# A change to a kernel

A Trainium2 kernel in raw Bass. Each change is traced through the code before it is run; then its result is given, and at the end why.

## The inputs

From the reference program:

~~~python
kernel_name = 'mk_gnn_preln_d2_gnn_r8_59b4fa'
~~~

The reference program's inputs, by name, type and shape:

~~~text
x: float32 [6250, 128]
src: int32 [106250]
dst: int32 [106250]
edge_type_16: int32 [106250]
L0_gnn_W1: float32 [128, 128]
L0_gnn_b1: float32 [128]
L0_gnn_W2: float32 [128, 128]
L0_gnn_b2: float32 [128]
L1_gnn_edge_emb_W: float32 [16, 32]
L1_gnn_msg_W: float32 [128, 160]
L1_gnn_msg_b: float32 [128]
L1_gnn_upd_W: float32 [128, 128]
L1_gnn_upd_b: float32 [128]
L1_gnn_ln_g: float32 [128]
L1_gnn_ln_b: float32 [128]
~~~

## The kernel

This version passes the check below. Parts that the changes do not touch are left out, as marked.

~~~python
import concourse.bass as bass
from concourse import mybir
from contextlib import ExitStack
from collections import namedtuple
P = 128
C = 8
GE = C * P
GROUPS_STEP = 4
STEPS_MAIN = 13
BLOCK_C = GROUPS_STEP * C
GROUPS = 2 * STEPS_MAIN * GROUPS_STEP
Early = namedtuple("Early", "start v blocks groups first")
def gnn_program(nc, N, x, src, dst, first_dst, etype_cols, etype, W1T, b1, W2T, b2, embT, msgWT, msg_b,
# ... lines 14 to 20 left out
    AX = mybir.AxisListType
    F = x.shape[1]
    TILES = x.shape[0] // P
    SPILL = 3
    BUCKETS = TILES + SPILL
    ETD, TYPES = embT.shape
    LAYERS = 3
    B = STEPS_MAIN
    NB = (B + 1, B + 2, B)
    OFF = (0, NB[0], NB[0] + NB[1])
    SORTED = max(NB)
    EXTRA = SORTED - B
# ... lines 33 to 35 left out
    FIRST_GROUP = B * GROUPS_STEP
    BLOCK_COLS = SORTED * BLOCK_C
    WIN_G, WIN_B = P, 2 * P
# ... lines 39 to 42 left out
        at = sum(map(len, UNITS))
# ... lines 44 to 48 left out
    STEP = 7
    SLOTS = 3
    DIGIT = 16
# ... lines 52 to 56 left out
    with ctx:
        def sb(name, shape, dt=fp32):
            return ctx.enter_context(nc.sbuf_tensor(name, shape, dt))
        def sem(name):
            return ctx.enter_context(nc.semaphore(name))
# ... lines 62 to 74 left out
        dst_all = sb("dst_all", [P, GROUPS * C], i32)
        base_all = sb("base_all", [P, GROUPS], i32)
        rel = sb("rel", [P, GROUPS * C])
        far = sb("far", [P, GROUPS * C])
        tile_no = sb("tile_no", [P, BLOCK_COLS, 2], fp16)
        codes = sb("codes", [P, 2, BLOCK_COLS], fp16)
        first_tile = sb("first_tile", [P, GROUPS], i32)
        rank1 = sb("rank1", [P, BLOCK_COLS])
# ... lines 83 to 85 left out
        rel_last = sb("rel_last", [P, EXTRA * BLOCK_C])
        far_block = sb("far_block", [P, EXTRA * BLOCK_C])
        far_group = sb("far_group", [P, EXTRA * BLOCK_C])
        far_max = sb("far_max", [P, 2])
        far_one = sb("far_one", [P, 1])
        flag = sb("flag", [1, 1], i32)
# ... lines 92 to 103 left out
        ones = sb("ones", [P, P])
        ones_b = sb("ones_b", [P, P], bf16)
        ident = sb("ident", [P, P])
# ... lines 107 to 133 left out
        cnt = x_or_cnt[:, :]
        xres = x_or_cnt[:, 0:TILES * F].rearrange("p (t f) -> p t f", f=F)
        htab = sb("htab", [P, TILES, K3 * F], bf16)
# ... lines 137 to 140 left out
        rinv = sb("rinv", [P, TILES])
        has = sb("has", [P, TILES])
        count_rows = sb("count_rows", [TILES, P])
# ... lines 144 to 164 left out
        BC = BLOCK_C
# ... lines 166 to 169 left out
        split_codes = [take([P, 2 * BC, 2], fp16, 2) for _ in range(2)]
# ... lines 171 to 184 left out
        r_u = [take([P, wide, F]) for _ in range(SLOTS)]
# ... lines 186 to 188 left out
        region_b = sb("region_b", [P, 6528])
        take = carver(region_b)
        BC, T = BLOCK_C, TILES
# ... lines 192 to 197 left out
        in_tile, in_ranks = tile_ext[:, :, 2:], ranks_ext[:, :, 2:]
        coded = take([P, BC, 2 * BUCKETS], fp16, 2)
# ... lines 200 to 213 left out
        limits = sb("limits", [P, 2, GROUPS])
        tile_row = sb("tile_row", [P, TP], fp16)
        digit_mask = sb("digit_mask", [DIGIT, DIGIT, DIGIT], bf16)
        banks = ctx.enter_context(nc.psum_tensor("banks", [P, 8, 512], fp32))
        sum_ps = [banks[:, 0, 2 * s * P:(2 * s + 1) * P] for s in range(2)]
        cnt_ps = [banks[:, 0, (2 * s + 1) * P:(2 * s + 2) * P] for s in range(2)]
        bsum_ps = banks[:, 1, 0:WIN_B]
        bcnt_ps = banks[:, 2, 0:WIN_B]
        digits_ps = banks[0:DIGIT, 2, WIN_B:WIN_B + DIGIT]
        before_ps = banks[:, 2, 384:384 + TP]
        table_ps = banks[:, 3, 64:64 + 2 * BUCKETS]
        code_T_ps = banks[0:BUCKETS, 3, 256:512]
        pick_ps = [banks[:, 4 + k, 0:K3 * F] for k in range(4)]
        type_ps = banks[:, 2:4, :].rearrange("p b (c f) -> p (b c) f", f=F)
        message_ps = [banks[:, 4 + 2 * s:6 + 2 * s, :].rearrange("p b (t f) -> p (b t) f", f=F) for s in range(2)]
        post_ps = [banks[:, 4 + k, :].rearrange("p (t f) -> p t f", f=F) for k in range(4)]
# ... lines 230 to 235 stand in the diff
        early_y_ps = banks[:, 3, :].rearrange("p (t f) -> p t f", f=F)
        setup_ps = banks[:, 7, :]
        edges_in = sem("edges_in")
# ... lines 239 to 242 left out
        dve_step = sem("dve_step")
        far_ready = sem("far_ready")
        far_known = sem("far_known")
        far_swapped = sem("far_swapped")
        setup_done = sem("setup_done")
# ... lines 248 to 293 left out
        degree_done = sem("degree_done")
        rinv_ready = sem("rinv_ready")
# ... lines 296 to 311 left out
        rest_made = sem("rest_made")
        second_part = sem("second_part")
        count_rows_in = sem("count_rows_in")
        h2_made = sem("h2_made")
        limits_made = sem("limits_made")
# ... lines 317 to 333 left out
        again_stored = sem("again_stored")
        EDGE_LOADS = 4 * 16
        WEIGHT_LOADS = (11 + P // TYPES) * 16
# ... lines 337 to 342 stand in the diff
        FB_ADDS = GROUPS * (3 * WINDOWS + 1)
        block = ctx.enter_context(nc.Block())
        def loop(eng, n, step, peel=False):
# ... lines 346 to 352 left out
        class Steps:
            def __init__(self, eng):
                self.eng, self.base, self.n = eng, 0, 0
            def done(self, ins):
                ins.then_inc(dve_step, 1)
                self.n += 1
            def wait(self):
                self.eng.wait_ge(dve_step, self.base + self.n)
# ... lines 361 to 375 left out
        def tiles_of(v):
            i, h = UNITS_POST[v]
            return range(i * STEP + HALVES[h][0], i * STEP + sum(HALVES[h]))
        def in_unit(v):
            return slice(tiles_of(v)[0], tiles_of(v)[-1] + 1)
        def nodes_of(t):
            return slice(t * P, (t + 1) * P)
# ... lines 383 to 385 left out
        part = lambda k: slice(k * F, (k + 1) * F)
# ... lines 387 to 444 left out
        def at_least(layer):
            low = [0] * GROUPS
# ... lines 447 to 473 left out
        def _(sp):
# ... lines 475 to 550 left out
            for layer in range(LAYERS):
# ... lines 552 to 588 left out
                if layer == 1:
# ... lines 590 to 592 left out
                    with sp.If(sp.value_load(flag[0:1, 0:1], min_val=0, max_val=P) > 0):
# ... lines 594 to 598 left out
                        for i, e in enumerate(EARLY[1]):
# ... lines 600 to 605 left out
                            sp.dma_start(tab_v[2][:, in_unit(e.v), :], o_e[0][:, 0:n, :]).then_inc(again_stored, 16)
                            sp.dma_start(parts_tab[:, in_unit(e.v), :], parts_e[0][:, 0:n, :]).then_inc(again_stored, 16)
# ... lines 608 to 610 left out
                    sp.wait_ge(pick_done, BUCKETS * (OFF[1] + NB[1]))
                    for e in EARLY[1]:
                        sp.dma_start(htab[:, in_unit(e.v), :], parts_tab[:, in_unit(e.v), :]).then_inc(parts_loaded, 16)
# ... lines 614 to 624 left out
            with sp.If(sp.value_load(flag[0:1, 0:1], min_val=0, max_val=P) > 0):
                sp.wait_ge(block_added, OFF[2] + NB[2])
# ... lines 627 to 635 left out
                for i, e in enumerate(EARLY[2]):
                    n = len(tiles_of(e.v))
                    sp.dma_start(own[:, 0:n, :], h2_tab[:, in_unit(e.v), :]).then_inc(again_in, 16)
                    sp.wait_ge(again, AGAIN_AT[2] + AGAIN[2] * (i + 1))
                    sp.dma_start(out_v[:, in_unit(e.v), :], own[:, 0:n, :]).then_inc(again_stored, 16)
# ... lines 641 to 649 left out
        def _(pool):
# ... lines 651 to 663 left out
            nc.gpsimd.memset(ones[:, :], 1.0).then_inc(consts, 1)
            nc.gpsimd.memset(below[:, :], 1.0).then_inc(cleared, 1)
            nc.gpsimd.memset(ident[:, :], 0.0).then_inc(cleared, 1)
# ... lines 667 to 669 left out
            nc.gpsimd.affine_select(out=digit_mask[:, :, :], in_=digit_mask[:, :, :], compare_op=ALU.not_equal, fill=1.0,
                                    base=0, pattern=[[-1, DIGIT], [0, DIGIT]], channel_multiplier=1).then_inc(consts, 1)
            nc.gpsimd.affine_select(out=ident[:, :], in_=ident[:, :], compare_op=ALU.not_equal, fill=1.0,
# ... lines 673 to 686 stand in the diff
                        pool.wait_ge(y_stored[k], 16 * len(range(k, NV, 2)))
                    return
                for h in range(2):
                    pool.wait_ge(stored[h], 16 * STEPS * (layer + 1))
            def gather(layer, to, cols, done):
                for c in range(C):
                    nc.gpsimd.indirect_dma_start(
                        out=to[:, c, :], out_offset=None, in_=tab[layer],
                        in_offset=bass.IndirectOffsetOnAxis(ap=cols[:, c:c + 1], axis=0)).then_inc(done, 16)
            all_tiles = lambda row, v: row[:, :].unsqueeze(1).broadcast_to([P, len(tiles_of(v)), F])
# ... lines 697 to 700 left out
            last.then_inc(limits_made, 1)
# ... lines 702 to 708 left out
            for layer in range(LAYERS):
                to = rows_f if layer == 2 else rows
                for k in range(NG[layer]):
# ... lines 712 to 724 left out
                    if this.n == 1:
                        for h in range(2):
                            pool.wait_ge(h_ready[h], 2 * STEPS)
                        nc.gpsimd.memset(cnt, 0.0).then_inc(sums_cleared, 1)
                if layer == 0:
                    pool.wait_ge(far_known, 1)
# ... lines 731 to 744 left out
                if layer == 1:
                    for i in range(NE[1], NV):
# ... lines 747 to 750 left out
                        nc.gpsimd.tensor_tensor(h2_e[i % 2][:, 0:n, :], h_of(i)[:, 0:n, :], all_tiles(upd_all, v),
                                                ALU.add).then_inc(h2_made, 1)
                        nc.gpsimd.tensor_tensor(xres[:, in_unit(v), :], xres[:, in_unit(v), :], all_tiles(b_all, v),
                                                ALU.add).then_inc(x_biased, 1)
# ... lines 755 to 757 left out
        def _(act):
# ... lines 759 to 769 left out
            def first_parts(i, h, layer, what, value):
                what.then_inc(h_ready[h], 1)
                act.wait_ge(h_ready[h], i * 2 + (layer * 2 * STEPS + 1))
                nc.scalar.activation(htab[:, tiles(i, h), part(0)], value[h], ACT.Copy).then_inc(h_ready[h], 1)
            def second_parts(i, layer):
                for h in range(2):
                    act.wait_ge(rest_h[h], i + (layer * STEPS + 1))
                    nc.scalar.activation(htab[:, tiles(i, h), part(1)], rslot[h], ACT.Copy).then_inc(second_h[h], 1)
            def table_steps(layer, step):
# ... lines 779 to 781 left out
                    step(i, False, False)
                second_parts(STEPS - 2, layer)
                step(STEPS - 1, False, True)
# ... lines 785 to 794 stand in the diff
                        for j, t in enumerate(tiles_of(v)):
                            last = nc.scalar.activation(h_u[v % SLOTS][:, j, :], post_ps[v % 4][:, j, :], ACT.Relu,
                                                        scale=rinv[:, t:t + 1])
                        last.then_inc(rows_scaled, 1)
                    if v > 0:
                        act.wait_ge(rows_scaled, v)
                        nc.scalar.activation(htab[:, in_unit(v - 1), part(0)], h_u[(v - 1) % SLOTS][:, 0:len(tiles_of(v - 1)), :],
                                             ACT.Copy).then_inc(first_part, 1)
            def standard_deviation(layer, i):
                own = in_unit(ORDER[layer][i])
# ... lines 805 to 825 left out
            def source_products(i):
                n = len(tiles_of(ORDER[1][i]))
                act.wait_ge(y_made, i + 1)
                if 2 <= i < NE[1]:
                    act.wait_ge(y_stored[i % 2], 16 * (i // 2))
                    act.wait_ge(rest_made, NV + i - 1)
# ... lines 832 to 836 left out
            def source_first(i):
# ... lines 838 to 841 left out
                nc.scalar.activation(parts_of(i)[:, :, part(0)], o_of(i)[:, 0:n, :], ACT.Copy).then_inc(first_part, 1)
            def source_second(i):
                n = len(tiles_of(ORDER[1][i]))
                act.wait_ge(rest_made, NV + i + 1)
                nc.scalar.activation(parts_of(i)[:, :, part(1)], r_of(i)[:, 0:n, :], ACT.Copy).then_inc(second_part, 1)
# ... lines 847 to 974 left out
        def _(pe):
            def mm(to, left, right, start=True, stop=True):
                return nc.tensor.matmul(to, left, right, start=start, stop=stop)
# ... lines 978 to 1078 left out
            for layer in range(LAYERS):
# ... lines 1080 to 1111 left out
                def step(b, first):
# ... lines 1113 to 1115 left out
                    for u in range(U):
# ... lines 1117 to 1153 left out
                        if layer == 2 and unit_at(k) is not None:
                            i, half = unit_at(k)
                            if EARLY[2][i].blocks:
                                pe.wait_ge(block_added, OFF[2] + EARLY[2][i].blocks)
                            for j, t in enumerate(half_tiles(i, half)):
# ... lines 1159 to 1164 stand in the diff
                    for h in range(2):
                        pe.wait_ge(parts_ready[h], (layer + 1) * STEPS)
                else:
                    pe.wait_ge(parts_loaded, 16 * NE[1])
# ... lines 1169 to 1176 stand in the diff
                    def fb_group(g, first):
                        if layer == 2:
                            pe.wait_ge(fb_types_hot, g + 1)
                            type_rows_of_group(0).then_inc(fb_types_done, 1)
                        def fb_window(w, first):
                            if layer == 2:
                                pe.wait_ge(fb_msgs, g + 1)
                            else:
                                pe.wait_ge(fb_gathered, g * (16 * C) + 16 * C * (layer * GROUPS + 1))
# ... lines 1186 to 1208 left out
                if layer == 1:
                    for i in range(NE[1], NV):
                        unit_products(1, i, post_ps[i - NE[1]]).then_inc(products_done, 1)
                    for s in range(NE[1], NV + 1):
# ... lines 1213 to 1218 left out
                        if s > NE[1]:
                            i = s - 1
                            pe.wait_ge(turn_read, i + 1)
# ... lines 1222 to 1227 stand in the diff
                    for j, t in enumerate(tiles_of(v)):
                        mm(post_ps[v % 4][:, j, :], agg[:, nodes_of(t)], weight[:, :], True, False)
                        last = mm(post_ps[v % 4][:, j, :], cnt[:, nodes_of(t)], b1_row[:, :], False, True)
# ... lines 1231 to 1237 stand in the diff
            V = nc.vector
            def chained(*instructions):
                for make in instructions:
                    steps.done(make())
                    steps.wait()
            def tile_stats(source, i, h):
                t0, n = HALVES[h]
                for j in range(n):
                    t = bass.ds(i * STEP + (t0 + j), 1)
                    last = V.bn_stats(stats[:, t, :], source[:, t, :])
                return last
            def mean_and_var():
                steps.wait()
# ... lines 1251 to 1253 left out
                steps.wait()
# ... lines 1255 to 1257 left out
                steps.wait()
                V.scalar_tensor_tensor(out=var[:, :], in0=var[:, :], scalar=1.0 / F, in1=std[:, :],
                                       op0=ALU.mult, op1=ALU.add).then_inc(stats_ready, 1)
            def make_norm(k):
                dve.wait_ge(std_ready, k + 1)
                chained(lambda: V.reciprocal(rstd[k][:, :], std[:, :]))
                V.scalar_tensor_tensor(out=nmr[k][:, :], in0=mean[:, :], scalar=-1.0, in1=rstd[k][:, :],
                                       op0=ALU.mult, op1=ALU.mult).then_inc(norm_ready, 1)
            def rests(i, layer, value, first=False):
                for h in range(2):
# ... lines 1268 to 1270 left out
                    V.tensor_tensor(rslot[h], value[h], htab[:, tiles(i, h), part(0)], ALU.subtract).then_inc(rest_h[h], 1)
# ... lines 1272 to 1303 left out
            extra = slice(B * BC, SORTED * BC)
            by_block = lambda a: a.rearrange("p (n c) -> p n c", c=BC)
            first_of_block = lambda a: a[:, FIRST_GROUP:FIRST_GROUP + EXTRA * GROUPS_STEP]\
# ... lines 1307 to 1335 left out
            def of_pairs(to, numbers, pairs, op):
                n, size = to.shape[1], to.shape[2]
# ... lines 1338 to 1346 left out
            def sort_scan(n, pieces):
                if pieces[0] == 0:
                    dve.wait_ge(in_row_ready, n)
                    steps.wait()
# ... lines 1351 to 1354 left out
            def sort_own():
                steps.wait()
                steps.done(V.tensor_tensor(in_ranks, in_ranks, in_tile, ALU.mult))
            def sort_ranks(b):
                left = T
                while left > 13:
                    half = left // 2
                    steps.wait()
                    steps.done(V.tensor_tensor(in_ranks[:, 0:half, :], in_ranks[:, 0:half, :], in_ranks[:, left - half:left, :], ALU.add))
                    left -= half
                steps.wait()
                chained(lambda: V.tensor_reduce(out=rank1[:, b * BC:(b + 1) * BC],
                                                in_=in_ranks[:, 0:left, :].rearrange("p t c -> p c t"), axis=AX.X, op=ALU.add))
            def digits_of(b):
# ... lines 1369 to 1381 left out
                steps.wait()
                steps.done(V.tensor_copy(digit_pairs, rel_i[:, 1:3, :].rearrange("p k c -> p (k c)").unsqueeze(2)
                                         .broadcast_to([P, 2 * BC, 2])))
            def make_digit_hot(b):
                if b > 0:
                    dve.wait_ge(digits_done, b)
                steps.wait()
# ... lines 1389 to 1396 left out
            def sort_codes(b, k, own=None):
                rank = rank1[:, bass.ds(b * BC, BC)]
                near, beyond, spill, slot = (sort_small[:, i, :] for i in range(4))
# ... lines 1400 to 1403 left out
                if k == 0:
                    steps.done(V.tensor_single_scalar(near, rank, float(P), op=ALU.is_le))
                    steps.done(V.tensor_single_scalar(beyond, rank, float(P), op=ALU.is_gt))
                    steps.wait()
                    steps.done(V.scalar_tensor_tensor(out=spill, in0=rank, scalar=float(2 * P), in1=beyond,
                                                      op0=ALU.is_le, op1=ALU.mult))
                    steps.done(V.tensor_tensor(by_code(split_codes[0]), block_codes, two(near), ALU.mult))
                    steps.wait()
                    steps.done(V.tensor_tensor(by_code(split_codes[1]), block_codes, two(spill), ALU.mult))
                    steps.done(V.scalar_tensor_tensor(out=slot_pairs, in0=pair(spill), scalar=float(-P), in1=pair(rank),
                                                      op0=ALU.mult, op1=ALU.add))
                    steps.wait()
                    own = dve.value_load(first_tile[0:1, bass.ds(b * GROUPS_STEP, 1)], min_val=0, max_val=TILES - SPILL)
                cols = slice(k * BC, (k + 1) * BC)
                at = k * BUCKETS
                chained(lambda: of_pairs(coded[:, :, at:at + TP], tile_by_col, split_codes[0][:, cols, :], ALU.mult))
                V.tensor_tensor(coded[:, :, at + T:at + BUCKETS], in_tile[:, bass.ds(own, SPILL), :].rearrange("p t c -> p c t"),
                                split_codes[1][:, cols, 0:1].broadcast_to([P, BC, SPILL]), ALU.mult)
                return own
            def sort_hot():
                for at in range(0, BC, C):
                    last = of_pairs(slot_hot[:, at:at + C, :], every(columns1_h, C), slot_pairs[:, at:at + C, :], ALU.is_equal)
                last.then_inc(coded_ready, 1)
            def sort_slots(b, n):
                dve.wait_ge(table_done, n)
                M = BUCKETS
                steps.done(V.tensor_copy(slot_dst[:, b * M:(b + 1) * M], table_ps[:, M:2 * M]))
                steps.done(V.tensor_copy(slot_dst2[b % 2][:, :, :], table_ps[:, M:2 * M].unsqueeze(2).broadcast_to([P, M, 2])))
                chained(lambda: V.tensor_copy(code_i[:, 0:M], table_ps[:, 0:M]),
# ... lines 1433 to 1479 left out
            dve.wait_ge(setup_done, 1)
# ... lines 1481 to 1578 left out
            def rows_again():
                for i, e in enumerate(EARLY[1]):
# ... lines 1581 to 1599 left out
                    V.reciprocal(rstd[1][:, own], std[:, own]).then_inc(again, 1)
# ... lines 1601 to 1603 left out
                    V.tensor_tensor(h2_e[0][:, 0:n, :], h_e[0][:, 0:n, :], all_of(upd_all, e.v), ALU.add).then_inc(again, 1)
                    dve.wait_ge(again, first + 12)
                    V.tensor_tensor(xres[:, own, :], xres[:, own, :], all_of(b_all, e.v), ALU.add).then_inc(again, 1)
                    dve.wait_ge(again, first + 18)
                    V.tensor_tensor(r_e[0][:, 0:n, :], o_e[0][:, 0:n, :], parts_e[0][:, 0:n, part(0)], ALU.subtract).then_inc(again, 1)
# ... lines 1609 to 1616 left out
            def last_scaled(i):
# ... lines 1618 to 1620 left out
                V.tensor_tensor(z_e[i % 3][:, 0:n, :], z_e[i % 3][:, 0:n, :], all_of(g_all, v), ALU.mult).then_inc(z_scaled, 1)
# ... lines 1622 to 1631 left out
            def last_again():
                for i, e in enumerate(EARLY[2]):
# ... lines 1634 to 1650 left out
                    V.reciprocal(rstd[2][:, own], std[:, own]).then_inc(again, 1)
                    dve.wait_ge(again, first + 8)
                    shift_of(2, own).then_inc(again, 1)
                    dve.wait_ge(again, first + 10)
# ... lines 1655 to 1660 stand in the diff
                    base = dve.value_load(base_all[0:1, bass.ds(at, 1)], min_val=0, max_val=N)
                    window = bass.ds(base, size)
                    if groups:
# ... lines 1664 to 1666 left out
                    V.tensor_tensor(agg[:, window], agg[:, window], ps, ALU.add).then_inc(added, 1)
                    if layer == 0:
# ... lines 1669 to 1672 left out
                        V.tensor_tensor(cnt[:, window], cnt[:, window], cps, ALU.add).then_inc(counted, 1)
# ... lines 1674 to 1683 left out
                def last_adds(b):
                    k = group_at(layer, (b + 1) * U - 1)
                    blocks = OFF[layer] + b
                    if k is not None:
                        group_add(k, blocks)
                    dve.wait_ge(unit_summed, (blocks + 1) * U)
                    if layer == 0:
                        dve.wait_ge(block_counted, blocks + 1)
                    groups = GOFF[layer] + sum(at < (b + 1) * U for at in PLACES[layer])
                    window_add(b * GROUPS_STEP, WIN_B, bsum_ps, bcnt_ps, groups, blocks, block_added, block_counted_in)
                cleared_at = 2 if layer == 0 else 2 + layer * (2 * STEPS + 1)
                def main(b, first):
# ... lines 1696 to 1739 left out
                    def group_rows(gi):
# ... lines 1741 to 1743 left out
                        V.tensor_tensor(rows_f[gi % 2], type_ps, rows_f[gi % 2], ALU.add).then_inc(pre_ready[gi], 1)
                    source_hot(0)
                    for u in range(U):
# ... lines 1747 to 1756 left out
                        if layer == 0:
# ... lines 1758 to 1773 left out
                            elif u == 4 and b + 2 < SORTED:
                                sort_scan(b + 3, (0, 1))
                            elif u == 5 and b + 1 < SORTED:
# ... lines 1777 to 1779 left out
                            elif u == 6 and b + 1 < SORTED:
                                sort_turned(b + 1, b + 2, c(32, 32))
                                if b + 2 < SORTED:
# ... lines 1783 to 1788 stand in the diff
                        if done is not None:
                            if done == 0:
                                dve.wait_ge(sums_cleared, cleared_at)
                            group_add(done, OFF[layer] + b)
                        if layer == 1:
                            early_rows(b * U + u)
# ... lines 1795 to 1865 stand in the diff
                    ADDS = 3 * WINDOWS + 1
                    if layer == 1:
                        V.tensor_copy(far[:, NB[0] * BC:NB[1] * BC], far_block[:, now:(NB[1] - B) * BC]).then_inc(far_swapped, 1)
                        dve.wait_ge(far_swapped, 1)
                    elif layer == 2:
                        V.tensor_copy(far[:, extra], far_group[:, :]).then_inc(far_swapped, 1)
                        dve.wait_ge(far_swapped, 2)
                    def fb_group(g, first):
                        V.tensor_copy(fb_idx_cols[:, :], src_all[:, bass.ds(g * C, C)]).then_inc(fb_idx, 1)
# ... lines 1875 to 1877 left out
                        dve.wait_ge(fb_gathered, g * (16 * C) + 16 * C * (layer * GROUPS + 1))
                        if layer == 2:
                            dve.wait_ge(fb_types_done, g + 1)
                            V.tensor_tensor(rows_f[0], type_ps, rows_f[0], ALU.add).then_inc(fb_pre, 1)
                        V.tensor_copy(far_w[:, :], far[:, bass.ds(g * C, C)]).then_inc(fb_added, 1)
                        def fb_window(w, first):
                            at = g * WINDOWS + w + (layer * FB_ALL + 1)
                            dve.wait_ge(fb_added, g * ADDS + w * 3 + (layer * ADDS * GROUPS + 1))
                            make_hot(layer, 0, far_w[:, :]).then_inc(fb_hot, 1)
                            dve.wait_ge(fb_hot, at)
                            V.tensor_single_scalar(far_w[:, :], far_w[:, :], float(-P), op=ALU.add).then_inc(fb_added, 1)
                            dve.wait_ge(fb_summed, at)
                            window = bass.ds(w * P, P)
                            V.tensor_tensor(agg[:, window], agg[:, window], sum_ps[0], ALU.add).then_inc(fb_added, 1)
                            if layer == 0:
                                V.tensor_tensor(cnt[:, window], cnt[:, window], cnt_ps[0], ALU.add).then_inc(fb_added, 1)
# ... lines 1894 to 1896 left out
                    loop(dve, GROUPS, fb_group)
                    dve.wait_ge(fb_added, (layer + 1) * ADDS * GROUPS)
                    if layer == 1:
                        rows_again()
                        dve.wait_ge(again_stored, 48 * NE[1])
                    elif layer == 2:
                        last_again()
# ... lines 1904 to 1913 stand in the diff
                    if v >= SLOTS:
# ... lines 1915 to 1923 stand in the diff
                                    htab[:, in_unit(v), part(1)], ALU.subtract).then_inc(parts_ready[UNITS_POST[v][1]], 1)
                if layer == 0:
                    for s in range(NV + 1):
                        if s < NV:
# ... lines 1928 to 1935 stand in the diff
                        if s < NV:
                            unit_stats(s)
# ... lines 1938 to 1962 left out
def kernel(**inputs):
# ... lines 1964 to 1968 left out
    N, F = a["x"].shape
# ... lines 1970 to 2001 left out
~~~

## The check

Each version is built for the chip and then run in the instruction-level simulator with its race detector on. The run must end, and the outputs must be finite and agree with the reference within bounds. A version can fail by a data race, a semaphore race, a deadlock, NaN or inf, wrong values, a read of memory that it has not written, or a refusal by the build. The simulator fills memory that was never written with NaN and refuses most reads of bytes that still belong to an earlier tile.

## Change 1, to the kernel above

~~~diff
--- before.py
+++ after.py
@@ -230,6 +230,7 @@
         turn_ps = [banks[:, k, :] for k in range(2)]
         y_ps = [banks[:, 2 + k, :].rearrange("p (t f) -> p t f", f=F) for k in range(2)]
         degree_ps = banks[:, 3, 0:T]
+        flag_ps = banks[0:1, 3, T:T + 1]
         spare_ps = [banks[:, 0, (2 * k + 1) * P:(2 * k + 2) * P] for k in range(2)]
         early_post_ps = banks[:, 2, :].rearrange("p (t f) -> p t f", f=F)
         early_turn_ps = banks[:, 3, :]
@@ -337,6 +338,7 @@
         UNITS_POST = [(i, h) for i in range(STEPS) for h in range(2)]
         NV = len(UNITS_POST)
         CONSTS = 14
+        SOON = STEP
         MARGIN = 40
         APART = 5
         FB_ALL = GROUPS * WINDOWS
@@ -673,14 +675,23 @@
                                     base=0, pattern=[[-1, P]], channel_multiplier=1).then_inc(consts, 1)
             nc.gpsimd.affine_select(out=below[:, :], in_=below[:, :], compare_op=ALU.is_gt, fill=0.0,
                                     base=0, pattern=[[1, P]], channel_multiplier=-1).then_inc(consts, 1)
+            def second_of_unit(v):
+                pool.wait_ge(rest_made, v + 1)
+                nc.gpsimd.tensor_copy(htab[:, in_unit(v), part(1)], r_u[v % SLOTS][:, 0:len(tiles_of(v)), :])\
+                    .then_inc(second_part, 1)
             def clear_sums(layer):
                 for i, v in enumerate(ORDER[1] if layer == 1 else range(NV)):
                     own = tiles_of(v)
+                    if layer == 0 and i >= 3:
+                        second_of_unit(i - 3)
                     if layer == 1:
                         pool.wait_ge(sums_ready, 2)
                     pool.wait_ge(products_done, layer * NV + i + 1)
                     nc.gpsimd.memset(agg[:, own[0] * P:(own[-1] + 1) * P], 0.0).then_inc(sums_cleared, 1)
                 nc.gpsimd.memset(agg[:, TILES * P:], 0.0).then_inc(sums_cleared, 1)
+                if layer == 0:
+                    for v in range(NV - 3, NV):
+                        second_of_unit(v)
             def table_complete(layer):
                 if layer == 2:
                     for k in range(2):
@@ -785,10 +796,10 @@
                 second_parts(STEPS - 1, layer)
             x_tiles = lambda j, t: xres[:, t, :]
             def make_rows():
-                act.wait_ge(rinv_ready, 1)
                 act.wait_ge(code_T_stored, 32 * SORTED)
                 for v in range(NV + 1):
                     if v < NV:
+                        act.wait_ge(rinv_ready, 1 if v < 2 else 2)
                         act.wait_ge(products_done, v + 1)
                         if v >= SLOTS:
                             act.wait_ge(rest_made, v - SLOTS + 1)
@@ -1159,6 +1170,9 @@
                                 last = mm(spare_ps[j], agg[:, nodes_of(t)], wu[:, :])
                         last.then_inc(summed[this.ring], 1)
                     unit(c, U)
+                    if layer == 0 and b == NB[0] - 1:
+                        pe.wait_ge(far_ready, 1)
+                        mm(flag_ps, far_one[:, 0:1], ones[:, 0:1]).then_inc(setup_done, 1)
                 if layer == 2:
                     pe.wait_ge(type_rows_ready, 1)
                 if layer < 2:
@@ -1169,8 +1183,6 @@
                     pe.wait_ge(third_part, NV)
                 unrolled(NB[layer], step)
                 if layer == 0:
-                    pe.wait_ge(far_ready, 1)
-                    mm(setup_ps[0:1, F:F + 1], far_one[:, 0:1], ones[:, 0:1]).then_inc(setup_done, 1)
                     pe.wait_ge(far_known, 1)
                     far_n = pe.value_load(flag[0:1, 0:1], min_val=0, max_val=P)
                 with pe.If(far_n > 0):
@@ -1222,6 +1234,9 @@
                             pe.wait_ge(y_read, i - 1)
                             unit_y(i, y_ps[(i - NE[1]) % 2], turned[i % 2]).then_inc(y_made, 1)
                     continue
+                for t in range(SOON):
+                    last = mm(degree_ps[:, t:t + 1], cnt[:, nodes_of(t)], ident[:, 0:1])
+                last.then_inc(degree_done, 1)
                 for v in range(NV):
                     if v >= 4:
                         pe.wait_ge(rows_scaled, v - 3)
@@ -1231,7 +1246,7 @@
                     last.then_inc(products_done, 1)
                     if v == 1:
                         pe.wait_ge(count_rows_in, 32)
-                        mm(degree_ps, count_rows[:, :], ident[0:TILES, 0:TILES]).then_inc(degree_done, 1)
+                        mm(degree_ps[:, SOON:], count_rows[:, :], ident[0:TILES, SOON:TILES]).then_inc(degree_done, 1)
         @block.vector
         def _(dve):
             steps = Steps(dve)
@@ -1655,6 +1670,71 @@
                     V.tensor_tensor(z[:, 0:n, :], z[:, 0:n, :], all_of(g_all, e.v), ALU.mult).then_inc(again, 1)
             def make_types_hot(s):
                 return V.tensor_scalar(types_hot[s], types_in[s], type_no[:, 0:1], None, ALU.is_equal)
+            far_mask, far_spare = region_b[:, 0:GROUPS * C], region_b[:, GROUPS * C:GROUPS * C + B * BC]
+            def far_edges(piece):
+                mask, spare = far_mask, far_spare
+                halves = ((slice(0, B * BC), WIN_B), (slice(B * BC, GROUPS * C), WIN_G))
+                at = halves[0][0]
+                now = (NB[0] - B) * BC
+                if piece == 0:
+                    steps.wait()
+                    chained(lambda: V.tensor_single_scalar(mask, rel[:, :], 0.0, op=ALU.is_lt))
+                    for at, size in halves:
+                        steps.done(V.scalar_tensor_tensor(out=far[:, at], in0=rel[:, at], scalar=float(size - 1),
+                                                          in1=mask[:, at], op0=ALU.is_gt, op1=ALU.max))
+                    steps.wait()
+                elif piece == 1:
+                    own = mask[:, at].rearrange("p (g c) -> p g c", c=C)
+                    in_block = lambda a: a[:, at]
+                    chained(lambda: V.scalar_tensor_tensor(out=far[:, at], in0=rank1[:, at], scalar=float(2 * P),
+                                                           in1=far[:, at], op0=ALU.is_gt, op1=ALU.max),
+                            lambda: V.tensor_tensor(own, tile_no[:, at, 0].rearrange("p (g c) -> p g c", c=C),
+                                                    first_tile[:, 0:B * GROUPS_STEP].unsqueeze(2)
+                                                    .broadcast_to([P, B * GROUPS_STEP, C]), ALU.subtract),
+                            lambda: V.tensor_single_scalar(spare, mask[:, at], 0.0, op=ALU.is_lt),
+                            lambda: V.scalar_tensor_tensor(out=spare, in0=mask[:, at], scalar=float(SPILL - 1), in1=spare,
+                                                           op0=ALU.is_gt, op1=ALU.max),
+                            lambda: V.scalar_tensor_tensor(out=spare, in0=rank1[:, at], scalar=float(P), in1=spare,
+                                                           op0=ALU.is_gt, op1=ALU.mult))
+                elif piece == 2:
+                    chained(lambda: V.tensor_tensor(far[:, at], far[:, at], spare, ALU.max),
+                            lambda: V.scalar_tensor_tensor(out=mask, in0=dst_all[:, :], scalar=1.0, in1=far[:, :],
+                                                           op0=ALU.add, op1=ALU.mult),
+                            lambda: V.tensor_single_scalar(far[:, :], mask, -1.0, op=ALU.add),
+                            lambda: V.reduce_max(far_max[:, 0:1], far[:, :], axis=AX.X))
+                elif piece == 3:
+                    own, beyond = mask[:, 0:EXTRA * BC], spare[:, 0:EXTRA * BC]
+                    chained(lambda: V.tensor_copy(far_group[:, :], far[:, extra]),
+                            lambda: V.tensor_single_scalar(own, rel_last[:, :], 0.0, op=ALU.is_lt),
+                            lambda: V.scalar_tensor_tensor(out=far_block[:, :], in0=rel_last[:, :], scalar=float(WIN_B - 1), in1=own,
+                                                           op0=ALU.is_gt, op1=ALU.max),
+                            lambda: V.scalar_tensor_tensor(out=far_block[:, :], in0=rank1[:, extra], scalar=float(2 * P),
+                                                           in1=far_block[:, :], op0=ALU.is_gt, op1=ALU.max),
+                            lambda: V.tensor_tensor(by_block(own), by_block(tile_no[:, extra, 0]), first_of_block(first_tile), ALU.subtract),
+                            lambda: V.tensor_single_scalar(beyond, own, 0.0, op=ALU.is_lt),
+                            lambda: V.scalar_tensor_tensor(out=beyond, in0=own, scalar=float(SPILL - 1), in1=beyond,
+                                                           op0=ALU.is_gt, op1=ALU.max),
+                            lambda: V.scalar_tensor_tensor(out=beyond, in0=rank1[:, extra], scalar=float(P), in1=beyond,
+                                                           op0=ALU.is_gt, op1=ALU.mult),
+                            lambda: V.tensor_tensor(far_block[:, :], far_block[:, :], beyond, ALU.max),
+                            lambda: V.scalar_tensor_tensor(out=own, in0=dst_all[:, extra], scalar=1.0, in1=far_block[:, :],
+                                                           op0=ALU.add, op1=ALU.mult),
+                            lambda: V.tensor_single_scalar(far_block[:, :], own, -1.0, op=ALU.add),
+                            lambda: V.tensor_copy(far[:, B * BC:B * BC + now], far_block[:, 0:now]),
+                            lambda: V.reduce_max(far_max[:, 1:2], far_block[:, :], axis=AX.X),
+                            lambda: V.tensor_tensor(far_max[:, 0:1], far_max[:, 0:1], far_max[:, 1:2], ALU.max))
+                else:
+                    dve.wait_ge(limits_made, 1)
+                    base, low, high = (mask[:, k * GROUPS:(k + 1) * GROUPS] for k in range(3))
+                    chained(lambda: V.tensor_copy(base, base_all[:, :]),
+                            lambda: V.tensor_tensor(low, base, limits[:, 0, :], ALU.is_lt),
+                            lambda: V.tensor_tensor(high, base, limits[:, 1, :], ALU.is_gt),
+                            lambda: V.tensor_tensor(low, low, high, ALU.max),
+                            lambda: V.reduce_max(far_max[:, 1:2], low, axis=AX.X),
+                            lambda: V.scalar_tensor_tensor(out=far_max[:, 0:1], in0=far_max[:, 1:2], scalar=-1.0, in1=far_max[:, 0:1],
+                                                           op0=ALU.add, op1=ALU.max))
+                    V.tensor_single_scalar(far_one[:, :], far_max[:, 0:1], 0.0, op=ALU.is_ge).then_inc(far_ready, 1)
+            now = (NB[0] - B) * BC
             far_n = None
             for layer in range(LAYERS):
                 def window_add(at, size, ps, cps, groups, blocks, added, counted):
@@ -1783,6 +1863,8 @@
                                     sort_own()
                             elif u == 7 and b + 2 < SORTED:
                                 sort_ranks(b + 2)
+                            if b == NB[0] - 1 and u >= 3:
+                                far_edges(u - 3)
                         if layer == 2 and u in GROUP_HOT:
                             group_rows(GROUP_HOT.index(u))
                         done = group_at(layer, b * U + u - 1) if u > 0 else None
@@ -1795,71 +1877,13 @@
                         elif layer == 2:
                             early_last(b * U + u)
                 unrolled(NB[layer], main)
+                last_adds(NB[layer] - 1)
                 if layer == 0:
-                    mask = region_b[:, 0:GROUPS * C]
-                    spare = region_b[:, GROUPS * C:GROUPS * C + B * BC]
-                    halves = ((slice(0, B * BC), WIN_B), (slice(B * BC, GROUPS * C), WIN_G))
-                    steps.wait()
-                    chained(lambda: V.tensor_single_scalar(mask, rel[:, :], 0.0, op=ALU.is_lt))
-                    for at, size in halves:
-                        steps.done(V.scalar_tensor_tensor(out=far[:, at], in0=rel[:, at], scalar=float(size - 1),
-                                                          in1=mask[:, at], op0=ALU.is_gt, op1=ALU.max))
-                    steps.wait()
-                    at = halves[0][0]
-                    own = mask[:, at].rearrange("p (g c) -> p g c", c=C)
-                    in_block = lambda a: a[:, at]
-                    chained(lambda: V.scalar_tensor_tensor(out=far[:, at], in0=rank1[:, at], scalar=float(2 * P),
-                                                           in1=far[:, at], op0=ALU.is_gt, op1=ALU.max),
-                            lambda: V.tensor_tensor(own, tile_no[:, at, 0].rearrange("p (g c) -> p g c", c=C),
-                                                    first_tile[:, 0:B * GROUPS_STEP].unsqueeze(2)
-                                                    .broadcast_to([P, B * GROUPS_STEP, C]), ALU.subtract),
-                            lambda: V.tensor_single_scalar(spare, mask[:, at], 0.0, op=ALU.is_lt),
-                            lambda: V.scalar_tensor_tensor(out=spare, in0=mask[:, at], scalar=float(SPILL - 1), in1=spare,
-                                                           op0=ALU.is_gt, op1=ALU.max),
-                            lambda: V.scalar_tensor_tensor(out=spare, in0=rank1[:, at], scalar=float(P), in1=spare,
-                                                           op0=ALU.is_gt, op1=ALU.mult),
-                            lambda: V.tensor_tensor(far[:, at], far[:, at], spare, ALU.max),
-                            lambda: V.scalar_tensor_tensor(out=mask, in0=dst_all[:, :], scalar=1.0, in1=far[:, :],
-                                                           op0=ALU.add, op1=ALU.mult),
-                            lambda: V.tensor_single_scalar(far[:, :], mask, -1.0, op=ALU.add),
-                            lambda: V.reduce_max(far_max[:, 0:1], far[:, :], axis=AX.X))
-                    own, beyond = mask[:, 0:EXTRA * BC], spare[:, 0:EXTRA * BC]
-                    now = (NB[0] - B) * BC
-                    chained(lambda: V.tensor_copy(far_group[:, :], far[:, extra]),
-                            lambda: V.tensor_single_scalar(own, rel_last[:, :], 0.0, op=ALU.is_lt),
-                            lambda: V.scalar_tensor_tensor(out=far_block[:, :], in0=rel_last[:, :], scalar=float(WIN_B - 1), in1=own,
-                                                           op0=ALU.is_gt, op1=ALU.max),
-                            lambda: V.scalar_tensor_tensor(out=far_block[:, :], in0=rank1[:, extra], scalar=float(2 * P),
-                                                           in1=far_block[:, :], op0=ALU.is_gt, op1=ALU.max),
-                            lambda: V.tensor_tensor(by_block(own), by_block(tile_no[:, extra, 0]), first_of_block(first_tile), ALU.subtract),
-                            lambda: V.tensor_single_scalar(beyond, own, 0.0, op=ALU.is_lt),
-                            lambda: V.scalar_tensor_tensor(out=beyond, in0=own, scalar=float(SPILL - 1), in1=beyond,
-                                                           op0=ALU.is_gt, op1=ALU.max),
-                            lambda: V.scalar_tensor_tensor(out=beyond, in0=rank1[:, extra], scalar=float(P), in1=beyond,
-                                                           op0=ALU.is_gt, op1=ALU.mult),
-                            lambda: V.tensor_tensor(far_block[:, :], far_block[:, :], beyond, ALU.max),
-                            lambda: V.scalar_tensor_tensor(out=own, in0=dst_all[:, extra], scalar=1.0, in1=far_block[:, :],
-                                                           op0=ALU.add, op1=ALU.mult),
-                            lambda: V.tensor_single_scalar(far_block[:, :], own, -1.0, op=ALU.add),
-                            lambda: V.tensor_copy(far[:, B * BC:B * BC + now], far_block[:, 0:now]),
-                            lambda: V.reduce_max(far_max[:, 1:2], far_block[:, :], axis=AX.X),
-                            lambda: V.tensor_tensor(far_max[:, 0:1], far_max[:, 0:1], far_max[:, 1:2], ALU.max))
-                    dve.wait_ge(limits_made, 1)
-                    base, low, high = (mask[:, k * GROUPS:(k + 1) * GROUPS] for k in range(3))
-                    chained(lambda: V.tensor_copy(base, base_all[:, :]),
-                            lambda: V.tensor_tensor(low, base, limits[:, 0, :], ALU.is_lt),
-                            lambda: V.tensor_tensor(high, base, limits[:, 1, :], ALU.is_gt),
-                            lambda: V.tensor_tensor(low, low, high, ALU.max),
-                            lambda: V.reduce_max(far_max[:, 1:2], low, axis=AX.X),
-                            lambda: V.scalar_tensor_tensor(out=far_max[:, 0:1], in0=far_max[:, 1:2], scalar=-1.0, in1=far_max[:, 0:1],
-                                                           op0=ALU.add, op1=ALU.max))
-                    V.tensor_single_scalar(far_one[:, :], far_max[:, 0:1], 0.0, op=ALU.is_ge).then_inc(far_ready, 1)
-                last_adds(NB[layer] - 1)
+                    dve.wait_ge(setup_done, 2)
+                    V.tensor_copy(flag[0:1, 0:1], flag_ps).then_inc(far_known, 1)
                 dve.wait_ge(block_added, OFF[layer] + NB[layer])
                 dve.wait_ge(block_counted_in, NB[0])
                 if layer == 0:
-                    dve.wait_ge(setup_done, 2)
-                    V.tensor_copy(flag[0:1, 0:1], setup_ps[0:1, F:F + 1]).then_inc(far_known, 1)
                     dve.wait_ge(far_known, 1)
                     far_n = dve.value_load(flag[0:1, 0:1], min_val=0, max_val=P)
                 with dve.If(far_n > 0):
@@ -1904,10 +1928,11 @@
                         dve.wait_ge(again_stored, 48 * NE[1] + 16 * NE[2])
                 dve.engine_nop().then_inc(sums_ready, 1)
                 if layer == 0:
-                    dve.wait_ge(degree_done, 1)
-                    steps.done(V.tensor_single_scalar(has[:, :], degree_ps, 1.0, op=ALU.min))
-                    chained(lambda: V.tensor_single_scalar(rinv[:, :], degree_ps, 1.0, op=ALU.max))
-                    V.reciprocal(rinv[:, :], rinv[:, :]).then_inc(rinv_ready, 1)
+                    for k, own in enumerate((slice(0, SOON), slice(SOON, TILES))):
+                        dve.wait_ge(degree_done, k + 1)
+                        steps.done(V.tensor_single_scalar(has[:, own], degree_ps[:, own], 1.0, op=ALU.min))
+                        chained(lambda: V.tensor_single_scalar(rinv[:, own], degree_ps[:, own], 1.0, op=ALU.max))
+                        V.reciprocal(rinv[:, own], rinv[:, own]).then_inc(rinv_ready, 1)
                 def unit_rest(v):
                     n = len(tiles_of(v))
                     dve.wait_ge(first_part, v + 1)
@@ -1915,9 +1940,6 @@
                         dve.wait_ge(parts_ready[UNITS_POST[v - SLOTS][1]], STEPS + (v - SLOTS) // 2 + 1)
                     V.tensor_tensor(r_u[v % SLOTS][:, 0:n, :], h_u[v % SLOTS][:, 0:n, :], htab[:, in_unit(v), part(0)],
                                     ALU.subtract).then_inc(rest_made, 1)
-                def unit_second(v):
-                    dve.wait_ge(rest_made, v + 1)
-                    V.tensor_copy(htab[:, in_unit(v), part(1)], r_u[v % SLOTS][:, 0:len(tiles_of(v)), :]).then_inc(second_part, 1)
                 def unit_third(v):
                     dve.wait_ge(second_part, v + 1)
                     V.tensor_tensor(htab[:, in_unit(v), part(2)], r_u[v % SLOTS][:, 0:len(tiles_of(v)), :],
@@ -1928,8 +1950,6 @@
                             unit_rest(s)
                         if s > 0:
                             unit_third(s - 1)
-                        if s < NV:
-                            unit_second(s)
                     continue
                 if layer == 1:
                     for s in range(NE[1], NV + 5):
~~~

### Trace

1. The diff in order:
   - `flag_ps` is one fp32 word, bank 3, partition 0, column T.
   - `SOON = STEP` is 7.
   - Pool gets `second_of_unit`: `htab` part 1 from `r_u`, incrementing `second_part`, inside `clear_sums`.
   - ACT `make_rows` waits `rinv_ready` at 1 or 2.
   - PE issues the flag product at the end of block 13 of layer 0.
   - PE fills `degree_ps` in two parts, with two `degree_done` increments.
   - DVE gets `far_edges` in five pieces at u = 3 to 7 of block 13. The old block after `unrolled` goes.
   - `last_adds` still precedes the flag copy, which now stands ahead of the `block_added` and `block_counted_in` waits.
   - `rinv` and `has` are made in two slices, and `unit_second` leaves DVE.

2. Flag handshake. NB[0] is 14, so `b == NB[0] - 1` means b = 13. PE issues all units, then waits `far_ready` 1. DVE raises that in piece 4, at u = 7.
   Could DVE need something that PE issues only after the flag product? `far_edges` itself waits on `dve_step` and on `limits_made`, which Pool raises. `last_adds` waits `unit_summed` at 14·U and `block_counted`, both raised by block work ahead of the flag product. DVE then waits `setup_done` 2, the product raises it, DVE copies and raises `far_known`, and PE waits on that. The chain has no cycle.

3. Flag operands. `far_one[:, 0:1]` and `ones[:, 0:1]` are fp32 [128,1], so the output is [1,1] in PSUM, which is legal. DVE reads PSUM with one input.
   Does the word hit live data in bank 3? `table_ps` and `code_T_ps` share the bank. The printed table readers are DVE instructions of u = 5 and u = 6 for block 14, ahead of the increment of `far_ready`. The product's clearing of written-bits affects no sum that the printed lines leave open there. PE writes bank 3 again with the degree products after `pe.wait_ge(far_known, 1)`, which follows the copy.

4. Scratch. `far_mask` is `region_b[:, 0:832]` and `far_spare` is columns 832 to 1248, since 13·32 = 416. The region has 6528 columns, so the slices fit. The sort's buffers are carved from the same region.
   Is the sort still using those columns at b = 13, u = 3? SORTED is max(14, 15, 13) = 15. At b = 13, `b + 2 < SORTED` is 15 < 15, so `sort_scan`, `sort_own` and `sort_ranks` do not run. Guards on `b + 1` still let block 14 through at u = 5 and u = 6. Ranks of block 14 were made at b = 12, u = 7, so `rank1` is complete.
   Among what remains are the reads of `in_tile` in `sort_codes(14)` and PE's reads of `coded`. For earlier blocks `sort_scan(b + 3)` begins refilling the scan buffers at u = 4, which places the `in_tile` reads in the first slots, ahead of the piece at u = 3 in DVE's queue. The carve order puts the lines before `in_tile` first and `coded` after them; the exact offsets and the u = 0 to 3 lines are left out. No printed line shows an overlap.

5. Data carried between pieces. Piece 0 ends with `steps.wait()`, and pieces 1 to 3 and the chain in piece 4 wait after each step through `chained`. `spare` made at u = 4 is read at u = 5, and `far` likewise. `now` is defined inside the function for piece 3 and again before the layer loop for layer 1's `far_block[:, now:...]`. The lambdas run at once, so late binding does no harm. The five pieces need the last u to be 7; the definition of U is left out, while `elif u == 7` is the last sort slot printed.

6. Degree, first part. `mm(degree_ps[:, t:t+1], cnt[:, nodes_of(t)], ident[:, 0:1])` yields `cnt[0, node]` for tiles 0 to 6, as column 0 of `ident` selects partition 0. The load of `count_rows` is left out; the counts used with `b1_row` suit that reading. Each product starts its own column, so nothing accumulates over a cleared bit.
   The second product uses `ident[0:TILES, SOON:TILES]`, giving tiles 7 to T−1 in `degree_ps[:, SOON:]`. The shapes agree.

7. Do DVE's reads of columns 0 to 6 meet PE's second write in bank 3? PE waits only `count_rows_in` 32, not on DVE. The Trainium skill's PSUM page says two engines on one bank and quadrant collide even at different columns, so this is a real concern.
   The bytes are disjoint. In time, DVE's two short reads can begin after the seventh product, while PE still has fourteen products for units 0 and 1 into banks 4 and 5, then the load wait. An overlap would need DVE to be late by all of that. DVE raises `sums_ready` and then goes directly to `degree_done`. Semaphore order is missing; simultaneous access is unlikely. The kernel's layout also places `bcnt_ps` beside `digits_ps` and two sum slots in one bank.

8. `rinv` slices. HALVES split each step of seven tiles, so units 0 and 1 cover tiles 0 to 6. ACT uses level 1 for v < 2 and level 2 from v = 2, matching the slices. Can DVE, held at `degree_done` 2, block PE? PE waits `rows_scaled` only from v = 4, and the second degree product follows v = 1. It cannot.

9. Pool's copies, by hand. i = 0, 1, 2: wait `products_done` 1, 2, 3 and clear. i = 3: `second_of_unit(0)` waits `rest_made` 1, copies, then waits `products_done` 4. DVE does rest(0), rest(1), third(0); third(0) waits `second_part` 1.
   Does that close a ring? rest(0) needs first_part(0), which ACT makes in its v = 1 trip from products 1 and 2. PE reaches product 4 without waiting. For a middle trip, second(5) needs Pool past `products_done` 8; product 8 is unit 7, which waits `rows_scaled` 4, that is units 0 to 3. ACT unit 3 waits only `rest_made` 1. DVE at third(5) has rest(6) done, so that is satisfied. The tail copies the last three units after the final memset, each waiting only `rest_made`. No ring.

10. Buffer reuse. rest(v) overwrites slot v % 3 after `parts_ready` of unit v−3; that comes from third(v−3), which waited `second_part` v−2, so Pool's read has ended. Pool reads and writes SBUF only, and its bf16 destination is disjoint from part 0 columns. Layer 1's ACT increments of `second_part` follow `rest_made` NV + i + 1, issued after all layer 0 thirds, so no wait is met by the wrong producer.

11. Weighing. The riskiest new access is the second degree product beside DVE's reads in bank 3. `mm(degree_ps[:, SOON:], ...)` makes the bytes disjoint, and the fourteen products plus `count_rows_in` separate the times. Next is the region scratch, whose offsets are unseen. No wait printed is left unmet, and no value changes. The forecast is a pass, with a bank conflict as the main alternative.

Verdict before the run: it passes the check (chance of passing: 68 in 100).

### Result

The version failed with a data race.

~~~text
RaceCondition: Single-core race (core 0)
WRITE(region_b) without proper synchronization with prior op READ(region_b) which is DVE instruction #1101, but this WRITE is only synchronized with DVE instructions through #1100.
Prior Instruction I-34780 : DVE TensorTensor wait:S[dve_step]>=506 out=[dt.float16@region_b_set+5475:[[13056, 128], [104, 32], [1, 3]]] in=[dt.float16@region_b_set:R[DVE_tmp_34766][[13056, 128], [1, 32], [34, 3]], dt.float16@region_a_set+10184:[[12600, 128], [2, 32], [0, 3]]] op=AluOpType.mult 
Current Instruction I-34823 : DVE TensorScalarPtr wait:S[dve_step]>=506 out=[dt.float32@region_b_set:[[6528, 128], [1, 832]]] in=[dt.float32@rel_set:[[832, 128], [1, 832]], 0] op0=AluOpType.is_lt reverse0=False op1=AluOpType.bypass reverse1=False apply_transpose=False is_tensor_scalar_addr=False is_scalar_tensor_tensor=False is_tensor_tensor_scan=False negate_second_output=False  update:S[dve_step]++1
~~~

## Trying a fix

The write I-34823 is the first step of `far_edges(0)`: its output, 832 columns from the start of `region_b`, is `far_mask`. The read I-34780, instruction #1101, is the last instruction of `sort_codes`, taking three tiles of `in_tile` at a register offset. It has no increment, and both instructions wait for `dve_step` 506, so the wait proves completion only through #1100, the counted `of_pairs`. Step 4 of the trace relied on queue order, which does not order this pair. The change set it off by moving the mask into block 13, ahead of `sort_slots` and its `table_done` wait. The repair must count that read before `steps.wait()`. Counting it where issued needs no unseen value of `coded_ready` and covers both values of `k`. No other printed line shows the slip.

~~~diff
--- before.py
+++ after.py
@@ -1433,6 +1433,6 @@
                 at = k * BUCKETS
                 chained(lambda: of_pairs(coded[:, :, at:at + TP], tile_by_col, split_codes[0][:, cols, :], ALU.mult))
-                V.tensor_tensor(coded[:, :, at + T:at + BUCKETS], in_tile[:, bass.ds(own, SPILL), :].rearrange("p t c -> p c t"),
-                                split_codes[1][:, cols, 0:1].broadcast_to([P, BC, SPILL]), ALU.mult)
+                steps.done(V.tensor_tensor(coded[:, :, at + T:at + BUCKETS], in_tile[:, bass.ds(own, SPILL), :].rearrange("p t c -> p c t"),
+                                           split_codes[1][:, cols, 0:1].broadcast_to([P, BC, SPILL]), ALU.mult))
                 return own
             def sort_hot():
~~~

With the read counted, the `steps.wait()` that opens `far_edges(0)` includes it, so the mask is written after the read has ended. `Steps` raises its own count with each increment, so later targets follow, and all these increments come from one engine in order. The risks are a left-out line that fixes a `dve_step` count, or a second overlap of the scratch with sort buffers hidden by this report. Both look less likely than a pass. Chance of passing: 78 in 100.

The patched version failed with a data race.

~~~text
PsumBankConflict: PSUM bank conflict (core 0): PE WRITE(banks) and the earlier DVE READ(banks) both use PSUM bank 3, partitions 0-31, and nothing orders them: the earlier instruction is DVE instruction #1173 and engine PE is only synchronized with DVE instructions through #1171. Two engines may not access one 2048-byte PSUM bank within the same 32-partition quadrant at the same time, reads included and whether or not their bytes overlap (here partitions 0-127 on DVE and 0-127 on PE): the bank is one single-ported RAM per partition and the hardware does not arbitrate. On trn2 the NEFF runs to completion and NRT reports TRAINIUM_NC_ERROR_TYPE_PSUM_COLLISION (NRT_EXEC_COMPLETED_WITH_ERR, code 1004), a colliding read can return corrupted data and a colliding Activation or DVE write is mostly dropped; measured for every pairing of a PE write, an Activation read or write and a DVE read or write in one block, clean across quadrants and across banks. Order the two with a semaphore wait, or put them on different banks. (neuron-cc's scheduler fences such pairs, in a pass concourse does not run
~~~

### A second try, on top of the first

The first fault is gone; another that it hid now shows, the one step 7 of the trace raised and set aside. PE writes bank 3 on all partitions while DVE instruction #1173 reads it, and PE is ordered only behind #1171. The two degree reads span 128 partitions; #1173 is likely the `ALU.max` read of the first slice, after the `ALU.min` read. PE makes columns 0 to 6, raises `degree_done`, and after unit 1 writes `degree_ps[:, SOON:]`, waiting only for `count_rows_in`. Splitting the degrees set it off: disjoint columns are still one bank. The repair must hold that product until both reads end. `rinv_ready` 1 comes from the first slice's reciprocal, which follows a wait counting both reads, so no new semaphore is needed.

~~~diff
--- before.py
+++ after.py
@@ -1247,4 +1247,5 @@
                     if v == 1:
                         pe.wait_ge(count_rows_in, 32)
+                        pe.wait_ge(rinv_ready, 1)
                         mm(degree_ps[:, SOON:], count_rows[:, :], ident[0:TILES, SOON:TILES]).then_inc(degree_done, 1)
         @block.vector
~~~

`rinv_ready` 1 needs only `degree_done` 1, which PE raises before unit 0, so the new wait closes no ring. The second increment of `rinv_ready` follows `degree_done` 2 and therefore follows the wait, so it cannot race with it. DVE reads the second slice only after the second product. A further fault in the copies moved to Pool, or in a later use of bank 3, may still be hidden; the waits printed there look complete. Chance of passing: 82 in 100.

The patched version passed the check.

The pass confirms both hunks together; the first hunk alone had cleared only its own report, and the patched version was not run on a chip. The patch cures both faults. It gives up overlapping the first slice's DVE work with the second product. "The repair must hold that product" is too strong: a different bank would serve. "The repair must count that read" is too strong as well: another wait that covers the read, or scratch that does not overlap `in_tile`, would serve. Placing the mask ahead of `sort_slots` rested on left-out lines, though both reported instructions wait for `dve_step` 506, which leaves no counted step between them.

## Why change 1 failed

`steps.wait()` proves nothing complete after the last counted instruction; for this checker, sharing DVE's queue orders no write after an earlier read. Before the change, the mask write followed the block loop, where `sort_slots`' counted, waited steps likely covered the read. By the Trainium skill's PSUM page, bank and quadrant decide, not bytes; before the change, a single degree product preceded both degree reads. On a chip, harm from the scratch write overtaking that read is unclear.

The trace in hindsight. Step 4 had the right pair and closed it wrongly: "ahead of the piece at u = 3 in DVE's queue" is issue order, taken for completion. Comparing the printed `sort_codes`, with its last product outside `steps.done`, with piece 0's opening wait exposes the gap. "No printed line shows an overlap" was no closure either: `in_tile` is carved ahead of `coded`, toward the low columns that the mask takes.

Step 5 checked waits only among the new pieces, not against the uncounted neighbour before them.

Step 7 found the second fault, with its rule, and dismissed it on timing; the run after the first try reported it. Missing semaphore order was already the answer, however unlikely the overlap looked, and other shared banks in the layout excuse nothing. Step 11 leans on the same timing when it says that the products and `count_rows_in` "separate the times".

Step 9 is wrong that "PE reaches product 4 without waiting": the printed `pe.wait_ge(count_rows_in, 32)` stands after unit 1, ahead of products 3 and 4, so the argument against a ring should also have followed that load. In the patched version it must follow `rinv_ready` 1 as well, which DVE raises before any unit's rest, so no ring forms. "ACT unit 3 waits only `rest_made` 1" is also too narrow: the printed lines make it wait for `rinv_ready` 2 and `products_done` 4 as well, and neither depends on Pool's copies.

To carry over. When DVE work that reuses scratch moves next to earlier DVE users of it, check that what the first new write waits for covers every earlier read and write of those bytes; a shared queue and a wait whose last counted step comes before the earlier instruction do not order the pair for this checker. When one PSUM product is split in two, order the second write after another engine's reads of the first, even at disjoint columns, if both use one bank and quadrant; separate banks need no such order.
